# GCN dense stage: hidden-layer matmuls contracted over all 128 partitions with a zero-padded weight tile and zero-padded transposed input

A Trainium2 kernel in raw Bass, reviewed for correctness before it was run.

## The reference

~~~python
import numpy as np
import jax
import jax.numpy as jnp
def _softmax(x, axis=-1):
    return jax.nn.softmax(x, axis=axis)
def _gelu(x):
    return jax.nn.gelu(x, approximate=True)
def _silu(x):
    return jax.nn.silu(x)
def _sigmoid(x):
    return jax.nn.sigmoid(x)
def _layernorm(x, axis=-1, eps=1e-05):
    m = jnp.mean(x, axis=axis, keepdims=True)
    v = jnp.var(x, axis=axis, keepdims=True)
    return (x - m) / jnp.sqrt(v + eps)
def _scatter_add(tgt, idx, src, axis=0):
    return tgt.at[idx].add(src)
def _segment_sum(src, seg, n):
    return jax.ops.segment_sum(src, seg, n)
kernel_name = 'mk_gnn_resnorm_d2_gnn_r8_c67f00'
def setup_inputs(seed: int=0):
    np.random.seed(seed)
    _w = jnp.asarray
    def _rec_inputs():
        import jax
        import jax.numpy as jnp
        _gk = jax.random.key(seed)
        x = -0.000202 + 1 * jax.random.normal(jax.random.fold_in(_gk, 1), (12500, 64), jnp.float32)
        _s = jax.random.randint(jax.random.fold_in(_gk, 2), (100000,), 0, 12500, jnp.int32)
        _d = jax.random.randint(jax.random.fold_in(_gk, 3), (100000,), 0, 12500, jnp.int32)
        _loop = jnp.arange(12500, dtype=jnp.int32)
        src = jnp.concatenate([_s, _d, _loop])
        dst = jnp.concatenate([_d, _s, _loop])
        _o = jnp.argsort(dst, stable=True)
        src = src[_o]
        dst = dst[_o]
        return (x, src, dst)
    x, src, dst = _rec_inputs()
    def _L0_gnn_setup():
        import jax, jax.numpy as jnp
        import numpy as np
        N_NODES = 12500
        N_EDGES = 200000
        F_DIM = 64
        H_DIM = 256
        K_CLUSTERS = 64
        key = jax.random.key(seed)
        ks = jax.random.split(key, 9)
        X = jax.random.normal(ks[0], (N_NODES, F_DIM), dtype=jnp.float32)
        ei_feat = jax.random.randint(ks[1], (2, N_EDGES), 0, N_NODES, dtype=jnp.int64)
        batch = jnp.zeros((N_NODES,), dtype=jnp.int64)
        h2 = H_DIM // 2
        W_nuc = jax.random.normal(ks[2], (32, h2), dtype=jnp.float32) / np.sqrt(32.0)
        b_nuc = jnp.zeros((h2,), dtype=jnp.float32)
        W_surf = jax.random.normal(ks[3], (32, h2), dtype=jnp.float32) / np.sqrt(32.0)
        b_surf = jnp.zeros((h2,), dtype=jnp.float32)
        W_fuse = jax.random.normal(ks[4], (H_DIM, K_CLUSTERS), dtype=jnp.float32) / np.sqrt(float(H_DIM))
        b_fuse = jnp.zeros((K_CLUSTERS,), dtype=jnp.float32)
        return {'X': X, 'ei_feat': ei_feat, 'batch': batch, 'W_nuc': W_nuc, 'b_nuc': b_nuc, 'W_surf': W_surf, 'b_surf': b_surf, 'W_fuse': W_fuse, 'b_fuse': b_fuse}
    _L0_gnn_all = _L0_gnn_setup()
    _L0_gnn_in = {k: v for k, v in _L0_gnn_all.items() if k in ('W_nuc', 'b_nuc', 'W_surf', 'b_surf', 'W_fuse', 'b_fuse')}
    del _L0_gnn_all
    def _L1_gnn_setup():
        import jax, jax.numpy as jnp
        import numpy as np
        N, E = (12500, 200000)
        D_NODE, D_HID_M, D_OUT_M = (64, 128, 64)
        D_HID_U, D_OUT_U = (128, 64)
        def _glorot(key, shape):
            fan_in, fan_out = shape
            lim = (6.0 / (fan_in + fan_out)) ** 0.5
            return jax.random.uniform(key, shape, jnp.float32, -lim, lim)
        def _mlp3(x, W1, b1, W2, b2, W3, b3):
            h = jax.nn.relu(x @ W1 + b1)
            h = jax.nn.relu(h @ W2 + b2)
            return h @ W3 + b3
        key = jax.random.key(seed)
        ks = jax.random.split(key, 16)
        node_features = jax.random.normal(ks[0], (N, D_NODE), jnp.float32)
        edge_index = jax.random.randint(ks[1], (2, E), 0, N, jnp.int64)
        d_in_U = D_NODE + D_OUT_M
        return {'node_features': node_features, 'edge_index': edge_index, 'WM1': _glorot(ks[2], (D_NODE, D_HID_M)), 'bM1': jnp.zeros((D_HID_M,), jnp.float32), 'WM2': _glorot(ks[3], (D_HID_M, D_HID_M)), 'bM2': jnp.zeros((D_HID_M,), jnp.float32), 'WM3': _glorot(ks[4], (D_HID_M, D_OUT_M)), 'bM3': jnp.zeros((D_OUT_M,), jnp.float32), 'WU1': _glorot(ks[5], (d_in_U, D_HID_U)), 'bU1': jnp.zeros((D_HID_U,), jnp.float32), 'WU2': _glorot(ks[6], (D_HID_U, D_HID_U)), 'bU2': jnp.zeros((D_HID_U,), jnp.float32), 'WU3': _glorot(ks[7], (D_HID_U, D_OUT_U)), 'bU3': jnp.zeros((D_OUT_U,), jnp.float32)}
    _L1_gnn_all = _L1_gnn_setup()
    _L1_gnn_in = {k: v for k, v in _L1_gnn_all.items() if k in ('WM1', 'bM1', 'WM2', 'bM2', 'WM3', 'bM3', 'WU1', 'bU1', 'WU2', 'bU2', 'WU3', 'bU3')}
    del _L1_gnn_all
    return {'x': x, 'src': src, 'dst': dst, 'L0_gnn_W_nuc': _L0_gnn_in['W_nuc'], 'L0_gnn_b_nuc': _L0_gnn_in['b_nuc'], 'L0_gnn_W_surf': _L0_gnn_in['W_surf'], 'L0_gnn_b_surf': _L0_gnn_in['b_surf'], 'L0_gnn_W_fuse': _L0_gnn_in['W_fuse'], 'L0_gnn_b_fuse': _L0_gnn_in['b_fuse'], 'L1_gnn_WM1': _L1_gnn_in['WM1'], 'L1_gnn_bM1': _L1_gnn_in['bM1'], 'L1_gnn_WM2': _L1_gnn_in['WM2'], 'L1_gnn_bM2': _L1_gnn_in['bM2'], 'L1_gnn_WM3': _L1_gnn_in['WM3'], 'L1_gnn_bM3': _L1_gnn_in['bM3'], 'L1_gnn_WU1': _L1_gnn_in['WU1'], 'L1_gnn_bU1': _L1_gnn_in['bU1'], 'L1_gnn_WU2': _L1_gnn_in['WU2'], 'L1_gnn_bU2': _L1_gnn_in['bU2'], 'L1_gnn_WU3': _L1_gnn_in['WU3'], 'L1_gnn_bU3': _L1_gnn_in['bU3']}
def reference(x, src, dst, L0_gnn_W_nuc, L0_gnn_b_nuc, L0_gnn_W_surf, L0_gnn_b_surf, L0_gnn_W_fuse, L0_gnn_b_fuse, L1_gnn_WM1, L1_gnn_bM1, L1_gnn_WM2, L1_gnn_bM2, L1_gnn_WM3, L1_gnn_bM3, L1_gnn_WU1, L1_gnn_bU1, L1_gnn_WU2, L1_gnn_bU2, L1_gnn_WU3, L1_gnn_bU3):
    import jax
    import jax.numpy as jnp
    def _L0_gnn_ref(X, ei_feat, batch, W_nuc, b_nuc, W_surf, b_surf, W_fuse, b_fuse):
        import jax, jax.numpy as jnp
        import numpy as np
        N_NODES = 12500
        N_EDGES = 200000
        F_DIM = 64
        H_DIM = 256
        K_CLUSTERS = 64
        N = X.shape[0]
        loop = jnp.arange(N)
        src = jnp.concatenate([ei_feat[0], loop])
        dst = jnp.concatenate([ei_feat[1], loop])
        deg = jax.ops.segment_sum(jnp.ones(src.shape[0], X.dtype), dst, num_segments=N)
        dinv = jnp.where(deg > 0, jax.lax.rsqrt(jnp.maximum(deg, 1.0)), 0.0)
        norm = dinv[src] * dinv[dst]
        def gcn(h, W, b):
            m = (h @ W)[src] * norm[:, None]
            return jax.ops.segment_sum(m, dst, num_segments=N) + b
        h_nuc = jax.nn.elu(gcn(X[:, :32], W_nuc, b_nuc))
        h_surf = jax.nn.elu(gcn(X[:, 32:], W_surf, b_surf))
        h_fused = jnp.concatenate([h_nuc, h_surf], axis=1)
        return jax.nn.softmax(gcn(h_fused, W_fuse, b_fuse), axis=1)
    def _L1_gnn_ref(node_features, edge_index, WM1, bM1, WM2, bM2, WM3, bM3, WU1, bU1, WU2, bU2, WU3, bU3):
        import jax, jax.numpy as jnp
        import numpy as np
        N, E = (12500, 200000)
        D_NODE, D_HID_M, D_OUT_M = (64, 128, 64)
        D_HID_U, D_OUT_U = (128, 64)
        def _glorot(key, shape):
            fan_in, fan_out = shape
            lim = (6.0 / (fan_in + fan_out)) ** 0.5
            return jax.random.uniform(key, shape, jnp.float32, -lim, lim)
        def _mlp3(x, W1, b1, W2, b2, W3, b3):
            h = jax.nn.relu(x @ W1 + b1)
            h = jax.nn.relu(h @ W2 + b2)
            return h @ W3 + b3
        source, destination = (edge_index[0], edge_index[1])
        message = node_features[source]
        y = _mlp3(message, WM1, bM1, WM2, bM2, WM3, bM3)
        z = jax.ops.segment_sum(y, destination, num_segments=node_features.shape[0])
        return _mlp3(jnp.concatenate([node_features, z], axis=-1), WU1, bU1, WU2, bU2, WU3, bU3)
    edge_index = jnp.stack([src, dst])
    batch0 = jnp.zeros((12500,), jnp.int32)
    x = _layernorm(x + _L0_gnn_ref(x, edge_index, batch0, L0_gnn_W_nuc, L0_gnn_b_nuc, L0_gnn_W_surf, L0_gnn_b_surf, L0_gnn_W_fuse, L0_gnn_b_fuse), axis=-1)
    x = _layernorm(x + _L1_gnn_ref(x, edge_index, L1_gnn_WM1, L1_gnn_bM1, L1_gnn_WM2, L1_gnn_bM2, L1_gnn_WM3, L1_gnn_bM3, L1_gnn_WU1, L1_gnn_bU1, L1_gnn_WU2, L1_gnn_bU2, L1_gnn_WU3, L1_gnn_bU3), axis=-1)
    return x
_drawn_inputs = setup_inputs
def setup_inputs(seed=0):
    import zlib
    import numpy as np
    out = dict(_drawn_inputs(seed))
    spreads = {'L0_gnn_b_nuc': (0.0, 0.8),
     'L0_gnn_b_surf': (0.0, 0.8),
     'L0_gnn_b_fuse': (0.0, 2.0),
     'L1_gnn_bM1': (0.0, 0.1),
     'L1_gnn_bM2': (0.0, 0.1),
     'L1_gnn_bM3': (0.0, 0.1),
     'L1_gnn_bU1': (0.0, 0.273),
     'L1_gnn_bU2': (0.0, 0.1),
     'L1_gnn_bU3': (0.0, 0.1)}
    factors = {'L0_gnn_W_nuc': 8.0, 'L0_gnn_W_surf': 8.0, 'L0_gnn_W_fuse': 8.0}
    for name, (base, spread) in spreads.items():
        noise = np.random.default_rng([zlib.crc32(name.encode()), seed]).standard_normal(out[name].shape)
        drawn = base * np.exp(spread * noise) if base else spread * noise
        out[name] = jnp.asarray(drawn.astype(out[name].dtype))
    for name, factor in factors.items():
        out[name] = (out[name] * factor).astype(out[name].dtype)
    return out
~~~

## The kernel before

This version passed the check below.

Parts that the change does not touch are left out, as marked.

~~~python
from contextlib import ExitStack
import concourse.bass as bass
from concourse import mybir
ALU = mybir.AluOpType
ACT = mybir.ActivationFunctionType
F32 = mybir.dt.float32
F16 = mybir.dt.float16
BF16 = mybir.dt.bfloat16
F8 = mybir.dt.float8e4
I32 = mybir.dt.int32
U32 = mybir.dt.uint32
U8 = mybir.dt.uint8
AX = mybir.AxisListType.X
P = 128
NODES = 12500
EDGES = 212500
F = 64
H = 128
NB = -(-NODES // P)
LAST = NODES - (NB - 1) * P
TILES = 1664
WN = 4
WB = P // WN
NBW = -(-NB // 4) * 4
GROUPS = NBW * WB // P
GC = 5
KEYS = NB * WN
PAD_DST = 16383
SINK = PAD_DST + 1
SUMROWS = SINK + P
DP = 2 * P
NP = NB // 2
PW = 2 * WB
MAXCOUNT = 16
REACH = 12
NEAR = MAXCOUNT - (P - 1 - MAXCOUNT) // REACH
EXP1 = 1 << 23
FAR = float(1 << 22)
MIDDLE = (WN - 1) / 2
UB = 7
UNITS = NB // UB
UN = UB * P
MLP_BYTES = 4 * (UB * F + 4 * UN + 4 * UB)
GCN_BYTES = 4 * (UB * F + 7 * UN)
EPS = 1e-5
class Chain:
    def __init__(self, eng, sem, base=0):
        self.eng, self.sem, self.base, self.n = eng, sem, base, 0
    def link(self, ins):
        self.n += 1
        ins.then_inc(self.sem, 1)
        self.eng.wait_ge(self.sem, self.base + self.n)
def stagger(eng, stages, count):
    depth = max(k for k, _ in stages)
    early = (depth + 3) // 2 * 2
    def step(s, odd, low, high):
        for k, body in stages:
            if low <= k <= high:
                body(s - k, (odd - k) % 2)
    for s in range(early):
        step(s, s % 2, 0, s)
    with eng.Fori(early // 2, count // 2) as i:
        for odd in range(2):
            step(2 * i + odd, odd, 0, depth)
    for s in range(count, count + depth):
        step(s, s % 2, s - count + 1, depth)
def wait_apart(eng, *waits):
    for _, value in waits:
        eng.compute_val(value)
    eng.wait_ge(waits[0][0], 1)
    for sem, value in waits:
        eng.wait_ge(sem, value)
def wait_past(eng, sem, value):
    if not (isinstance(value, int) and value < 1):
        eng.wait_ge(sem, value)
def over(col):
    return col.unsqueeze(2).broadcast_to((P, col.shape[1], F))
def each(row, blocks):
    return row[:, :].unsqueeze(1).broadcast_to((P, blocks, F))
def build(nc, a, out):
    with ExitStack() as ctx:
        def sb(name, shape, dt):
            return ctx.enter_context(nc.sbuf_tensor(name, shape, dt))
        def sem(name):
            return ctx.enter_context(nc.semaphore(name))
        counts_dram = nc.dram_tensor("counts_dram", (NP, P, NB * DP), U8).ap()
        feat_dram = nc.dram_tensor("feat_dram", (NB * P, F), F32).ap()
        sum_dram = nc.dram_tensor("sum_dram", (SUMROWS, F), F32).ap()
        X = sb("X", [P, NB, F], F32)
        Hf = sb("Hf", [P, NB, F], F32)
        HL = sb("HL", [P, NB, 2 * F], F16)
        region = sb("region", [P, 3, NB * DP], U8)
        keyT = sb("keyT", [P, GROUPS * P], F32)
        loT = sb("loT", [P, GROUPS * P], F16)
        deg = sb("deg", [P, NBW], F32)
        dinv = sb("dinv", [P, NB], F32)
        stat = sb("stat", [P, 3, NB], F32)
        ident = sb("ident", [P, P], F32)
        ones = sb("ones", [P, P], F32)
        iota_k = sb("iota_k", [P, KEYS], F16)
        stack = sb("stack", [P, F], F32)
        scales = sb("scales", [P, 2], F32)
        tops = sb("tops", [P, UNITS], F32)
        soft = sb("soft", [P, 3, 2, F], F32)
        soft_sums = sb("soft_sums", [P, 3, 4, 2], F32)
        merge = sb("merge", [P, F], F32)
        flag = sb("flag", [1, 1], I32)
        w_fuse = sb("w_fuse", [P, 2, F], F32)
        w_gcn = sb("w_gcn", [F, 2 * H], F32)
        b_gcn = sb("b_gcn", [P, 2], F32)
        b_fuse = sb("b_fuse", [P, F], F32)
        wm1 = sb("wm1", [F, H], F32)
        wm2 = sb("wm2", [H, H], F32)
        wm3 = sb("wm3", [H, F], F32)
        wu1 = sb("wu1", [2 * F, H], F32)
        wu2 = sb("wu2", [H, H], F32)
        wu3 = sb("wu3", [H, F], F32)
        b_hid = sb("b_hid", [P, 4], F32)
        b_m3 = sb("b_m3", [P, F], F32)
        b_u3 = sb("b_u3", [P, F], F32)
        counts8 = [region[:, b, :].bitcast(F8).rearrange("p (h d) -> p h d", d=DP) for b in range(3)]
        flat = region[:, :, :].rearrange("p a b -> p (a b)")
        def scratch(at, n, dt):
            return flat[:, at:at + 4 * n].bitcast(dt)
        def share(*shapes, start=0):
            at, views = start, []
            for rows, *dims in shapes:
                n = 1
                for d in dims:
                    n *= d
                view = scratch(at, n, F32)[0:rows, :]
                if len(dims) == 2:
                    view = view.rearrange("p (a b) -> p a b", b=dims[1])
                views.append(view)
                at += 4 * n
            return views
        x_blocks = a["x_blocks"].rearrange("(j p) f -> p j f", p=P)
        feat_blocks = feat_dram.rearrange("(j p) f -> p j f", p=P)
        sum_blocks = sum_dram[0:NB * P, :].rearrange("(j p) f -> p j f", p=P)
        iota_i = Hf[:, 0:7, :].bitcast(I32).rearrange("p a b -> p (a b)")
        tri_i = Hf[:, 7:9, :].bitcast(I32).rearrange("p a b -> p (a b)")
        sel_i = Hf[:, 9:11, :].bitcast(I32).rearrange("p a b -> p (a b)")
        base_i = Hf[:, 11:12, 0:GROUPS].bitcast(I32).rearrange("p a b -> p (a b)")
        before = sb("before", [P, P], F32)
        first = sb("first", [P, GROUPS], F32)
        base = sb("base", [P, GROUPS], F32)
        trash = sb("trash", [P, 1], F32)
        LANES = 4
        iota_l = sb("iota_l", [P, P, LANES], F16)
        def prepare():
            loads = [(w_fuse[:, 0, :], a["W_fuse"][0:P, :]), (w_fuse[:, 1, :], a["W_fuse"][P:2 * P, :]),
                     (w_gcn[0:32, 0:H], a["W_nuc"]), (w_gcn[32:64, H:2 * H], a["W_surf"]),
                     (wm1[:, :], a["WM1"]), (wm2[:, :], a["WM2"]), (wm3[:, :], a["WM3"]),
                     (wu1[:, :], a["WU1"]), (wu2[:, :], a["WU2"]), (wu3[:, :], a["WU3"])]
            columns = [(b_gcn[:, 0:1], "b_nuc"), (b_gcn[:, 1:2], "b_surf"), (b_hid[:, 0:1], "bM1"),
                       (b_hid[:, 1:2], "bM2"), (b_hid[:, 2:3], "bU1"), (b_hid[:, 3:4], "bU2")]
            rows = [(b_fuse, "b_fuse"), (b_m3, "bM3"), (b_u3, "bU3")]
            CHUNKS = GROUPS // GC
            N = GC * P
            row_i = scratch(0, TILES, I32)
            row_f = scratch(4 * TILES, TILES, F32)
            below = scratch(8 * TILES, TILES // 2, F32).bitcast(BF16)
            at = 10 * TILES
            got = [scratch(at + c * 4 * 4 * N, 4 * N, I32).rearrange("p (g r e) -> p g r e", g=GC, r=4)
                   for c in range(2)]
            at += 32 * N
            rel = scratch(at, 2 * N, F32).rearrange("p (g r e) -> p g r e", g=GC, r=2)
            pen = scratch(at + 8 * N, 2 * N, F32).rearrange("p (g r e) -> p g r e", g=GC, r=2)
            low_i = scratch(at + 16 * N, 2 * N, I32).rearrange("p (g r e) -> p g r e", g=GC, r=2)
            low_half = scratch(at + 16 * N, 2 * N, F32).bitcast(mybir.dt.uint16) \
                .rearrange("p (g r e h) -> p g r e h", g=GC, r=2, h=2)[:, :, 0, :, 0]
            at += 24 * N
            select = scratch(at, 16 * P, F32).rearrange("p (k e) -> p k e", e=P)
            at += 64 * P
            masks = scratch(at, 2 * N, F32).bitcast(BF16).rearrange("p (k m) -> p k m", k=WN)
            code = Hf[:, 16:16 + 2 * 2 * GC, :].rearrange("p (c g a) b -> p c g (a b)", c=2, g=GC)
            parts = HL[:, :, :].rearrange("p a b -> p (a b)")
            same = parts[:, 0:REACH * N].bitcast(BF16).rearrange("p (t g e) -> p t g e", t=REACH, g=GC)
            code_16 = parts[:, REACH * N:(REACH + 1) * N].bitcast(mybir.dt.uint16) \
                .rearrange("p (g e) -> p g e", g=GC)
            with nc.psum_tensor("ps_key", [P, 2, 2, 512], F32) as ps_key, \
                    nc.psum_tensor("ps_win", [P, 512], F32) as ps_win, \
                    nc.psum_tensor("ps_deg", [P, 512], F32) as ps_deg, \
                    nc.psum_tensor("ps_bad", [P, 512], F32) as ps_bad, \
                    nc.sbuf_tensor("rows_below", [P, GROUPS], F32) as rows_below, \
                    nc.sbuf_tensor("win_deg", [P, GROUPS * WN], F32) as win_deg, \
                    nc.sbuf_tensor("ones_16", [P, 2], BF16) as ones_16, \
                    nc.sbuf_tensor("pairs", [P, GROUPS // GC], F32) as pairs, \
                    nc.sbuf_tensor("bad", [P, 3], F32) as bad, nc.sbuf_tensor("sums", [1, 4], F32) as sums, \
                    nc.sbuf_tensor("row_of", [P, GROUPS], U32) as row_of:
# ... lines 191 to 199 left out
                with nc.Block() as block:
# ... lines 201 to 214 left out
                    def _(pool):
# ... lines 216 to 221 left out
                        nc.gpsimd.iota(sel_i[:, 0:P], pattern=[[-1, P]], base=0,
                                       channel_multiplier=WN).then_inc(iotas_made, 1)
                        nc.gpsimd.memset(w_gcn[:, :], 0.0).then_inc(zeroed, 1)
                        nc.gpsimd.memset(ones[:, :], 1.0).then_inc(ones_made, 1)
                        nc.gpsimd.memset(ones_16[:, :], 1.0).then_inc(ones_made, 1)
# ... lines 227 to 382 left out
        def general_degrees():
# ... lines 384 to 391 left out
            with nc.psum_tensor("ps_all", [P, 512], F32) as ps_all:
# ... lines 393 to 451 left out
        def two_parts(tag, loaded):
            tops_made = sem("tops_made" + tag)
            worst, spread, powers, sent, hi_made, low_made, step_t = (
                sem(n + tag) for n in ("worst", "spread", "powers", "sent", "hi", "low", "step_t"))
            cuts = [(UB * 2 * k, UB * 2 * (k + 1)) for k in range(UNITS // 2)]
            with nc.psum_tensor("ps_max" + tag, [P, 512], F32) as ps_max, \
                    nc.psum_tensor("ps_pow" + tag, [P, 512], F32) as ps_pow, \
                    nc.sbuf_tensor("top" + tag, [P, 1], F32) as top, \
                    nc.sbuf_tensor("bits" + tag, [1, 5], I32) as bits:
                with nc.Block() as block:
# ... lines 462 to 480 left out
                    def _(dve):
                        chain = Chain(dve, step_t)
                        if not loaded:
                            for u in range(UNITS):
                                last = nc.vector.tensor_reduce(
                                    tops[:, u:u + 1], Hf[:, UB * u:UB * u + UB, :].rearrange("p a b -> p (a b)"), AX,
                                    ALU.max, apply_absolute_value=True)
                            last.then_inc(tops_made, 1)
# ... lines 489 to 521 left out
        class Finish:
            A, B = 3, 8
# ... lines 524 to 575 left out
        def first_sum():
            RING, HOTS, LAG, GAP = 3, 16, 8, 3
            SLOTS = PW - GAP
            BATCH = 16
            DUOS = PW // 2
            DVE_DUOS = [9, 25]
            BEHIND = 11
            ACT_DUOS = [k for k in range(DUOS) if k not in DVE_DUOS]
            with nc.psum_tensor("ps_cnt", [P, 2 * RING, 512], F32) as ps_cnt, \
                    nc.psum_tensor("ps_out", [P, 512], F32) as ps_out, \
                    nc.psum_tensor("ps_node", [P, 512], F32) as ps_node, \
                    nc.sbuf_tensor("hot_k", [P, HOTS, KEYS], BF16) as hot_k, \
                    nc.sbuf_tensor("hot_l", [P, 2, BATCH // LANES, P, LANES], BF16) as hot_l, \
                    nc.sbuf_tensor("win_lo", [P, PW], F16) as win_lo, \
                    nc.sbuf_tensor("win_key", [P, PW], F32) as win_key, \
                    nc.sbuf_tensor("sums_t", [P, DP], F32) as sums_t:
# ... lines 592 to 719 left out
        def later_sum(tag, finish, loaded):
            with nc.psum_tensor("ps_sum" + tag, [P, 3, 512], F32) as ps_sum, \
                    nc.psum_tensor("ps_node" + tag, [P, 3, 512], F32) as ps_node, \
                    nc.sbuf_tensor("sums_t" + tag, [P, 3, DP], F32) as sums_t:
# ... lines 724 to 777 left out
        def general_sum(tag, add):
            src_i = scratch(0, TILES, I32)
            own = []
            def sem(name):
                own.append(nc.alloc_semaphore(name=name))
# ... lines 783 to 786 left out
            with nc.psum_tensor("ps_dst" + tag, [P, 512], F32) as ps_dst, \
                    nc.psum_tensor("ps_rows" + tag, [P, 512], F32) as ps_rows, \
                    nc.sbuf_tensor("rows_in" + tag, [P, F], F32) as rows_in, \
                    nc.sbuf_tensor("rows_out" + tag, [P, F], F32) as rows_out, \
                    nc.sbuf_tensor("diag" + tag, [P, P], F32) as diag, \
                    nc.sbuf_tensor("same" + tag, [P, P], F32) as same, \
                    nc.sbuf_tensor("earlier" + tag, [P, P], F32) as earlier, \
                    nc.sbuf_tensor("cols" + tag, [P, 5], F32) as cols, \
                    nc.sbuf_tensor("src_col" + tag, [P, 1], U32) as src_col, \
                    nc.sbuf_tensor("to_col" + tag, [P, 1], U32) as to_col:
# ... lines 797 to 817 left out
                        def tile(t):
                            chain = Chain(dve, step_g, 6 * t)
                            dve.wait_ge(gathered, 16 * t)
                            dve.wait_ge(scattered, 16 * t)
                            dve.wait_ge(summed, t)
                            nc.vector.tensor_copy(src_col[:, :].bitcast(I32), src_i[:, bass.ds(t, 1)]) \
                                .then_inc(src_ready, 1)
                            chain.link(nc.vector.tensor_copy(cols[:, 0:1], dst_i[:, bass.ds(t, 1)]))
                            nc.vector.tensor_scalar(diag[:, :], ident[:, :], cols[:, 0:1], None,
                                                    ALU.mult).then_inc(diag_ready, 1)
                            dve.wait_ge(dst_spread, t + 1)
                            nc.vector.tensor_scalar(same[:, :], ps_dst[:, 0:P], cols[:, 0:1], None,
                                                    ALU.is_equal).then_inc(same_ready, 1)
                            dve.wait_ge(same_ready, t + 1)
                            chain.link(nc.vector.tensor_tensor(earlier[:, :], same[:, :], before[:, :], ALU.mult))
                            chain.link(nc.vector.tensor_reduce(cols[:, 1:2], earlier[:, :], AX, ALU.max))
                            chain.link(nc.vector.tensor_tensor(cols[:, 2:3], trash[:, :], cols[:, 0:1], ALU.subtract))
                            chain.link(nc.vector.tensor_tensor(cols[:, 3:4], cols[:, 2:3], cols[:, 1:2], ALU.mult))
                            chain.link(nc.vector.tensor_tensor(cols[:, 4:5], cols[:, 3:4], cols[:, 0:1], ALU.add))
                            nc.vector.tensor_copy(to_col[:, :], cols[:, 4:5]).then_inc(to_ready, 1)
                            assert chain.n == 6
                        tile(0)
                        with dve.Fori(1, TILES) as t:
                            tile(t)
                    @block.gpsimd
                    def _(pool):
                        def tile(t):
                            wait_apart(pool, (src_ready, t + 1), (summed, t))
                            nc.gpsimd.indirect_dma_start(
                                out=rows_in[:, :], out_offset=None, in_=feat_dram,
                                in_offset=bass.IndirectOffsetOnAxis(ap=src_col[:, :], axis=0)).then_inc(gathered, 16)
                            wait_apart(pool, (rows_ready, t + 1), (to_ready, t + 1), (scattered, 16 * t))
                            nc.gpsimd.indirect_dma_start(
                                out=sum_dram, out_offset=bass.IndirectOffsetOnAxis(ap=to_col[:, :], axis=0),
                                in_=rows_out[:, :], in_offset=None, compute_op=ALU.add).then_inc(scattered, 16)
                        tile(0)
                        with pool.Fori(1, TILES) as t:
                            tile(t)
                        pool.wait_ge(scattered, 16 * TILES)
                    @block.tensor
                    def _(pe):
                        def tile(t):
                            pe.wait_ge(diag_ready, t + 1)
                            nc.tensor.matmul(ps_dst[:, 0:P], ones[:, :], diag[:, :], start=True,
                                             stop=True).then_inc(dst_spread, 1)
                            pe.wait_ge(same_ready, t + 1)
                            pe.wait_ge(gathered, 16 * (t + 1))
                            pe.wait_ge(rows_ready, t)
                            nc.tensor.matmul(ps_rows[:, 0:F], same[:, :], rows_in[:, :], start=True,
                                             stop=True).then_inc(summed, 1)
                        tile(0)
                        with pe.Fori(1, TILES) as t:
                            tile(t)
                    @block.scalar
                    def _(act):
                        def tile(t):
                            act.wait_ge(summed, t + 1)
                            act.wait_ge(scattered, 16 * t)
                            nc.scalar.activation(rows_out[:, :], ps_rows[:, 0:F], ACT.Copy).then_inc(rows_ready, 1)
                        tile(0)
                        with act.Fori(1, TILES) as t:
                            tile(t)
                fetched, totalled = sem("fetched" + tag), sem("totalled" + tag)
                got = scratch(0, NB * F, F32).rearrange("p (j f) -> p j f", f=F)
                with nc.Block() as block:
                    @block.sync
                    def _(sp):
                        sp.dma_start(got if add else Hf[:, :, :], sum_blocks).then_inc(fetched, 16)
                        sp.wait_ge(fetched, 16)
                    @block.vector
                    def _(dve):
                        if add:
                            dve.wait_ge(fetched, 16)
                            nc.vector.tensor_tensor(Hf[:, :, :], Hf[:, :, :], got, ALU.add).then_inc(totalled, 1)
            nc.clear_and_free_semaphores(own)
            nc.all_engine_barrier()
        def gcn_dense():
            with nc.psum_tensor("ps_t", [P, 2, 512], F32) as ps_t, \
                    nc.psum_tensor("ps_h", [P, 2, 2, 512], F32) as ps_h, \
                    nc.psum_tensor("ps_f", [P, 512], F32) as ps_f:
                bufs = [share((P, UB, F), (F, UN), (P, 2, UN), (P, 2, UN), (P, 2, UN), start=c * GCN_BYTES)
                        for c in range(2)]
                agg, agg_t, neg, lin, hid = zip(*bufs)
                scaled, turned, copied, hidden = sem("d_scaled"), sem("d_turned"), sem("d_copied"), sem("d_hidden")
                neg_made, exp_made, lin_made = sem("neg_made"), sem("exp_made"), sem("lin_made")
                elu_made, fused, out_made = sem("elu_made"), sem("fused"), sem("fused_out")
                halves = ((0, 512), (512, UN))
                with nc.Block() as block:
                    @block.gpsimd
                    def _(pool):
                        def scale(u, c):
                            wait_past(pool, turned, u - 1)
                            nc.gpsimd.tensor_tensor(agg[c], Hf[:, bass.ds(UB * u, UB), :],
                                                    over(dinv[:, bass.ds(UB * u, UB)]),
                                                    ALU.mult).then_inc(scaled, 1)
                        stagger(pool, [(0, scale)], UNITS)
                    @block.vector
                    def _(dve):
                        def negative(u, c):
                            wait_past(dve, elu_made, 2 * u - 2)
                            for m in range(2):
                                dve.wait_ge(lin_made, 2 * u + m + 1)
                                nc.vector.tensor_scalar(neg[c][:, m, :], lin[c][:, m, :], 0.0, None,
                                                        ALU.min).then_inc(neg_made, 1)
                        def elu(u, c):
                            wait_past(dve, fused, u - 1)
                            for m in range(2):
                                dve.wait_ge(exp_made, 2 * u + m + 1)
                                nc.vector.scalar_tensor_tensor(hid[c][:, m, :], neg[c][:, m, :], -1.0,
                                                               lin[c][:, m, :], ALU.add,
                                                               ALU.max).then_inc(elu_made, 1)
                        def leave(u, c):
                            dve.wait_ge(fused, u + 1)
                            nc.vector.tensor_tensor(Hf[:, bass.ds(UB * u, UB), :],
                                                    ps_f[:, 0:UB * F].rearrange("p (j f) -> p j f", f=F),
                                                    over(dinv[:, bass.ds(UB * u, UB)]),
                                                    ALU.mult).then_inc(out_made, 1)
                            dve.wait_ge(out_made, u + 1)
                            nc.vector.tensor_reduce(
                                tops[:, bass.ds(u, 1)],
                                Hf[:, bass.ds(UB * u, UB), :].rearrange("p j f -> p (j f)"), AX, ALU.max,
                                apply_absolute_value=True)
                        stagger(dve, [(3, elu), (4, leave), (2, negative)], UNITS)
                    @block.tensor
                    def _(pe):
                        def turn(u, c):
                            wait_apart(pe, (scaled, u + 1), *([(copied, u)] if not isinstance(u, int) or u else []))
                            for k in range(UB):
                                mm = nc.tensor.transpose(ps_t[0:F, k // 4, k % 4 * P:k % 4 * P + P], agg[c][:, k, :],
                                                         ident[:, :])
                            mm.then_inc(turned, 1)
                        def hide(u, c):
                            pe.wait_ge(copied, u + 1)
                            for m in range(2):
                                wait_past(pe, lin_made, 2 * u - 1 + m)
                                for h, (lo, up) in enumerate(halves):
                                    mm = nc.tensor.matmul(ps_h[:, m, h, 0:up - lo], w_gcn[:, m * H:(m + 1) * H],
                                                          agg_t[c][:, lo:up], start=True, stop=True)
                                mm.then_inc(hidden, 1)
                        def fuse(u, c):
                            pe.wait_ge(elu_made, 2 * u + 2)
                            wait_past(pe, out_made, u)
                            for k in range(UB):
                                for m in range(2):
                                    mm = nc.tensor.matmul(ps_f[:, F * k:F * k + F], hid[c][:, m, P * k:P * k + P],
                                                          w_fuse[:, m, :], start=m == 0, stop=m == 1)
                            mm.then_inc(fused, 1)
                        stagger(pe, [(4, fuse), (0, turn), (1, hide)], UNITS)
                    @block.scalar
                    def _(act):
                        def copy(u, c):
                            act.wait_ge(turned, u + 1)
                            wait_past(act, hidden, 2 * u - 2)
                            nc.scalar.activation(agg_t[c], ps_t[0:F, :, :].rearrange("p a b -> p (a b)")[:, 0:UN],
                                                 ACT.Copy).then_inc(copied, 1)
                        def linear(u, c):
                            wait_past(act, elu_made, 2 * u - 2)
                            for m in range(2):
                                act.wait_ge(hidden, 2 * u + m + 1)
                                nc.scalar.activation(
                                    lin[c][:, m, :], ps_h[:, m, :, :].rearrange("p a b -> p (a b)")[:, 0:UN],
                                    ACT.Identity, bias=b_gcn[:, m:m + 1]).then_inc(lin_made, 1)
                        def exp(u, c):
                            for m in range(2):
                                act.wait_ge(neg_made, 2 * u + m + 1)
                                nc.scalar.activation(neg[c][:, m, :], neg[c][:, m, :], ACT.Exp).then_inc(exp_made, 1)
                        stagger(act, [(1, copy), (3, exp), (2, linear)], UNITS)
        def mlp(tag, width, w1, w2, w3, hb, b3, last):
            with nc.psum_tensor("ps_t" + tag, [P, 2, 512], F32) as ps_t, \
                    nc.psum_tensor("ps_1" + tag, [P, 2, 512], F32) as ps_1, \
                    nc.psum_tensor("ps_2" + tag, [P, 2, 512], F32) as ps_2, \
                    nc.psum_tensor("ps_3" + tag, [P, 512], F32) as ps_3:
                bufs = [share((P, UB, width), (width, UN), (P, UN), (P, UN), (P, UB, F), (P, 4, UB),
                              start=c * MLP_BYTES) for c in range(2)]
                into, into_t, hid_1, hid_2, res, sums = zip(*bufs)
                taken, kept, turned, copied = (sem(n + tag) for n in ("m_taken", "m_kept", "m_turned", "m_copied"))
                one, one_act, two, two_act = (sem(n + tag) for n in ("m_one", "m_one_act", "m_two", "m_two_act"))
                three, biased = (sem(n + tag) for n in ("m_three", "m_biased"))
                halves = ((0, 512), (512, UN))
                def layer(ps, w, src):
                    for c, (lo, up) in enumerate(halves):
                        mm = nc.tensor.matmul(ps[:, c, 0:up - lo], w[:, :], src[:, lo:up], start=True, stop=True)
                    return mm
                def whole(ps, rows=P):
                    return ps[0:rows, :, :].rearrange("p a b -> p (a b)")[:, 0:UN]
                def unit(t, u):
                    return t[:, bass.ds(UB * u, UB), :]
                if last:
                    centred, squared, var_made, std_made, finished, stored, step_l = (
                        sem("l_" + n) for n in ("centred", "squared", "var_made", "std_made", "finished", "stored",
                                                "step"))
                    step_v, step_r = sem("l_step_v"), sem("l_step_r")
                else:
                    var_made, std_made, step_l = sem("n_var_made"), sem("n_std_made"), sem("n_step")
                with nc.Block() as block:
                    @block.gpsimd
                    def _(pool):
                        def take(u, c):
                            wait_past(pool, turned, u - 1)
                            nc.gpsimd.tensor_copy(into[c][:, :, F:2 * F], unit(Hf, u))
                            nc.gpsimd.tensor_copy(into[c][:, :, 0:F], unit(X, u)).then_inc(taken, 1)
                        def keep(u, c):
                            pool.wait_ge(taken, u + 1)
                            nc.gpsimd.tensor_copy(unit(X, u), into[c]).then_inc(kept, 1)
                        stagger(pool, [(0, take if last else keep)], UNITS)
                    @block.tensor
                    def _(pe):
                        def turn(u, c):
                            wait_apart(pe, (taken, u + 1), *([(copied, u)] if not isinstance(u, int) or u else []))
                            for k in range(UB):
                                mm = nc.tensor.transpose(ps_t[0:width, k // 4, k % 4 * P:k % 4 * P + P],
                                                         into[c][:, k, :], ident[:, :])
                            mm.then_inc(turned, 1)
                        def first(u, c):
                            pe.wait_ge(copied, u + 1)
                            wait_past(pe, one_act, u)
                            layer(ps_1, w1, into_t[c]).then_inc(one, 1)
                        def second(u, c):
                            pe.wait_ge(one_act, u + 1)
                            wait_past(pe, two_act, u)
                            layer(ps_2, w2, hid_1[c]).then_inc(two, 1)
                        def third(u, c):
                            pe.wait_ge(two_act, u + 1)
                            wait_past(pe, biased, u)
                            for k in range(UB):
                                mm = nc.tensor.matmul(ps_3[:, F * k:F * k + F], hid_2[c][:, P * k:P * k + P], w3[:, :],
                                                      start=True, stop=True)
                            mm.then_inc(three, 1)
                        stagger(pe, [(4, third), (0, turn), (2, second), (1, first)], UNITS)
                    @block.scalar
                    def _(act):
                        def copy(u, c):
                            act.wait_ge(turned, u + 1)
                            wait_past(act, one, u - 1)
                            nc.scalar.activation(into_t[c], whole(ps_t, width), ACT.Copy).then_inc(copied, 1)
                        def relu(u, c):
                            act.wait_ge(one, u + 1)
# ... lines 1055 to 1068 left out
                    def _(dve):
                        def norm(u, c):
                            wait_past(dve, turned, u - 1)
                            wait_past(dve, kept, u - 1)
                            nc.vector.tensor_tensor(into[c], unit(X, u), over(stat[:, 1, bass.ds(UB * u, UB)]),
                                                    ALU.mult).then_inc(taken, 1)
                        def relu(u, c):
# ... lines 1076 to 1079 left out
                        def leave(u, c):
# ... lines 1081 to 1083 left out
                            to = res[c] if last else unit(Hf, u)
                            nc.vector.tensor_tensor(to, ps_3[:, 0:UB * F].rearrange("p (j f) -> p j f", f=F),
                                                    each(b3, UB), ALU.add).then_inc(biased, 1)
                            dve.wait_ge(biased, u + 1)
                            if not last:
# ... lines 1089 to 1117 left out
                    if last:
                        full = out[0:(NB - 1) * P, :].rearrange("(j p) f -> p j f", p=P)
                        @block.sync
                        def _(sp):
                            def store(u, blocks):
                                wait_apart(sp, (finished, u + 1))
                                sp.dma_start(full[:, bass.ds(UB * u, blocks), :],
                                             X[:, bass.ds(UB * u, blocks), :]).then_inc(stored, 16)
                            store(0, UB)
                            with sp.Fori(1, UNITS - 1) as u:
                                store(u, UB)
                            store(UNITS - 1, UB - 1)
                            sp.dma_start(out[(NB - 1) * P:NODES, :], X[0:LAST, NB - 1, :]).then_inc(stored, 16)
                            sp.wait_ge(stored, 16 * (UNITS + 1))
# ... lines 1132 to 1166 left out
WEIGHTS = ["L0_gnn_W_nuc", "L0_gnn_b_nuc", "L0_gnn_W_surf", "L0_gnn_b_surf", "L0_gnn_W_fuse", "L0_gnn_b_fuse",
           "L1_gnn_WM1", "L1_gnn_bM1", "L1_gnn_WM2", "L1_gnn_bM2", "L1_gnn_WM3", "L1_gnn_bM3",
           "L1_gnn_WU1", "L1_gnn_bU1", "L1_gnn_WU2", "L1_gnn_bU2", "L1_gnn_WU3", "L1_gnn_bU3"]
def kernel(**inputs):
# ... lines 1171 to 1191 left out
    aps = {n: nc.dram_tensor(n + "_in", v.shape, mybir.dt.from_np(v.dtype), kind="ExternalInput").ap()
           for n, v in arrays.items()}
    out = nc.dram_tensor("out_dram", (NODES, F), F32, kind="ExternalOutput").ap()
# ... lines 1195 to 1198 left out
~~~

## The change

The hidden-layer matmuls of `gcn_dense` contracted over the 64 feature rows only. This version widens `w_gcn` and the two `agg_t` buffers to 128 partitions and keeps rows 64 to 127 at zero, so that each matmul uses the full height of the array and gives the same sums. VectorE clears the upper half of both `agg_t` buffers once at the start of the block. A new semaphore, `padded`, holds TensorE back until both clears are done, and ScalarE still refreshes only the lower 64 rows for each unit.

~~~diff
--- before.py
+++ after.py
@@ -105,9 +105,9 @@
         soft_sums = sb("soft_sums", [P, 3, 4, 2], F32)
         merge = sb("merge", [P, F], F32)
         flag = sb("flag", [1, 1], I32)
         w_fuse = sb("w_fuse", [P, 2, F], F32)
-        w_gcn = sb("w_gcn", [F, 2 * H], F32)
+        w_gcn = sb("w_gcn", [P, 2 * H], F32)
         b_gcn = sb("b_gcn", [P, 2], F32)
         b_fuse = sb("b_fuse", [P, F], F32)
         wm1 = sb("wm1", [F, H], F32)
         wm2 = sb("wm2", [H, H], F32)
@@ -894,11 +894,12 @@
         def gcn_dense():
             with nc.psum_tensor("ps_t", [P, 2, 512], F32) as ps_t, \
                     nc.psum_tensor("ps_h", [P, 2, 2, 512], F32) as ps_h, \
                     nc.psum_tensor("ps_f", [P, 512], F32) as ps_f:
-                bufs = [share((P, UB, F), (F, UN), (P, 2, UN), (P, 2, UN), (P, 2, UN), start=c * GCN_BYTES)
+                bufs = [share((P, UB, F), (P, UN), (P, 2, UN), (P, 2, UN), (P, 2, UN), start=c * GCN_BYTES)
                         for c in range(2)]
                 agg, agg_t, neg, lin, hid = zip(*bufs)
+                padded = sem("padded")
                 scaled, turned, copied, hidden = sem("d_scaled"), sem("d_turned"), sem("d_copied"), sem("d_hidden")
                 neg_made, exp_made, lin_made = sem("neg_made"), sem("exp_made"), sem("lin_made")
                 elu_made, fused, out_made = sem("elu_made"), sem("fused"), sem("fused_out")
                 halves = ((0, 512), (512, UN))
@@ -912,8 +913,10 @@
                                                     ALU.mult).then_inc(scaled, 1)
                         stagger(pool, [(0, scale)], UNITS)
                     @block.vector
                     def _(dve):
+                        for c in range(2):
+                            nc.vector.memset(agg_t[c][F:P], 0.0).then_inc(padded, 1)
                         def negative(u, c):
                             wait_past(dve, elu_made, 2 * u - 2)
                             for m in range(2):
                                 dve.wait_ge(lin_made, 2 * u + m + 1)
@@ -961,15 +964,16 @@
                                 for m in range(2):
                                     mm = nc.tensor.matmul(ps_f[:, F * k:F * k + F], hid[c][:, m, P * k:P * k + P],
                                                           w_fuse[:, m, :], start=m == 0, stop=m == 1)
                             mm.then_inc(fused, 1)
+                        pe.wait_ge(padded, 2)
                         stagger(pe, [(4, fuse), (0, turn), (1, hide)], UNITS)
                     @block.scalar
                     def _(act):
                         def copy(u, c):
                             act.wait_ge(turned, u + 1)
                             wait_past(act, hidden, 2 * u - 2)
-                            nc.scalar.activation(agg_t[c], ps_t[0:F, :, :].rearrange("p a b -> p (a b)")[:, 0:UN],
+                            nc.scalar.activation(agg_t[c][0:F], ps_t[0:F, :, :].rearrange("p a b -> p (a b)")[:, 0:UN],
                                                  ACT.Copy).then_inc(copied, 1)
                         def linear(u, c):
                             wait_past(act, elu_made, 2 * u - 2)
                             for m in range(2):
~~~

## The check

The check is the build for the chip, then a run in the instruction-level simulator with its race detector on. The run must end, and the outputs must be finite and agree with the reference within bounds. The ways it can end:

A. it passes
B. a data race: two accesses to the same memory (SBUF, PSUM or DRAM) that nothing orders, a PSUM bank conflict among them
C. a semaphore race: a wait that different increments can meet, or an increment or clear that is not ordered with a wait and can change what the wait sees
D. deadlock or hang: instructions wait on each other for ever, whether the build finds the cycle, the simulator stops, or the run times out
E. NaN or inf turns up in an output or on the way
F. wrong values: finite, but they differ from the reference by more than the check allows
G. a read of memory that was never written or still holds another tile's data, or an access out of bounds
H. the build refuses the kernel: no space, an operand or instruction that the hardware rules do not allow, or a check of the builder such as low-precision accumulation
I. the chip stops the program with an error

## The review, before the run

**Rows 64 to 127 of `w_gcn`.** These rows are now read by `w_gcn[:, m * H:(m + 1) * H]`. The clear in `prepare` is `nc.gpsimd.memset(w_gcn[:, :], 0.0)`, which takes the whole tile and so grows with the new shape. The two weight loads still fill only `[0:32, 0:H]` and `[32:64, H:2 * H]`. No NaN is left in the padding.

**Rows 64 to 127 of `agg_t`.** `nc.vector.memset(agg_t[c][F:P], 0.0)` runs for c = 0 and c = 1. ScalarE writes `agg_t[c][0:F]` only, so the zeros last for all 14 units. No other buffer of the stage touches them. Per partition the sizes are agg 1792, agg_t 3584, and neg, lin and hid 7168 bytes each. These sum to 26880, which equals `GCN_BYTES`. The two sets end at 53760 of the 75264 bytes in `region`. `share` advances by `4 * n` whatever the row count, so no offset moved.

**Order of the clear against its readers.** VectorE increments `padded` twice, with no wait before it. TensorE executes `pe.wait_ge(padded, 2)` before `stagger`, and a value of 2 needs both clears. Every `hide` follows in TensorE's program order. ScalarE's first `copy` waits for `turned`, which TensorE raises only after that wait. The clear is therefore also ordered before the ScalarE writes, even if the detector ignored the partition split.

**Order of the clear against the previous block.** This is the place that deserves the least trust, because VectorE now writes `region` at block entry and earlier phases use `region` for counts. GpSimd already wrote there at entry: `scale` for u = 0 and u = 1 has no effective wait and fills bytes 0–1791 and 26880–28671. Those lie in count buffers 0 and 1, and the new clears (1792–5375 and 28672–32255) fall in the same two buffers. The stage also reads `Hf` on GpSimd without a wait, although VectorE may have written it, and a DMA that only SP waited for may have used `region`. The existing kernel therefore depends on the block boundary ordering all engines and on earlier DMAs being drained. VectorE gets the same ordering.

**Reuse inside the loop.** `copy` still waits `hidden` at 2u − 2, that is, both matmul halves of unit u − 2, before it overwrites `agg_t[c]`. The clear never repeats, so it adds no write-after-read hazard.

**Semaphores.** `padded` has one producer engine, one waiter, a total of 2 and no clear. No cycle arises, since the clears wait on nothing. `gcn_dense` uses untagged names, so one call is intended. What cannot be seen is whether one more semaphore overruns the pool, or whether the name is already taken. Counting the visible groups and estimating the rest gives about 170 names, of which `general_sum` frees its own.

**Shapes and hardware rules.** The matmul is K = 128, M = 128, N = 512 or 384, with each output inside one PSUM bank. PSUM use stays at 2 + 4 + 1 = 7 banks. The memset is fp32 in SBUF, 64 partitions from partition 64, a quadrant boundary. `agg_t[c][0:F]` matches the 64-row, 896-column PSUM source. A single index on a two-dimensional view is the same kind of partial indexing as `tile[:]`.

**SBUF space.** A tile with fewer partitions already reserves its bytes on all 128, so `[P, 2 * H]` costs the same 1024 bytes per partition as before.

**Numerics.** The extra products are 0 × 0 and both padded operands are finite. The fp32 sums are unchanged.

Chances: A 92%, B 2%, C 1%, D 0.5%, E 0.5%, F 0.5%, G 0.5%, H 2.5%, I 0.5%.
Forecast: A.

## The result

The version passed the check.

## An earlier try

An earlier version of this change failed with a data race:

~~~text
RaceCondition: Serialization hazard (Pool instruction with Q7 core 0 writing SBUF partitions 64-79 then Pool instruction with Q7 core 4 writing SBUF partitions 64-79): the earlier instruction is Pool instruction #40 and engine Pool is only synchronized with Pool instructions through #38 when the current instruction issues; two Q7 cores both reading, or both writing, the same 16 SBUF partitions at the same time can corrupt data and hang the Pool engine (seen on trn2 hardware). Make the Pool engine wait for the earlier instruction's completion before it issues the current one.
Earlier instruction:
I-6048 :  PL Memset out=[dt.float32@region_set+1211392:[[18816, 64], [1, 896]]] mode=Const constant=0  update:S[padded1]++1
Current instruction:
I-6049 :  PL TensorTensor out=[dt.float32@region_set:[[18816, 128], [1, 448]]] in=[dt.float32@Hf_set:[[6272, 128], [1, 448]], dt.float32@dinv_set:[[98, 128], [1, 7], [0, 64]]] op=AluOpType.mult  update:S[d_scaled]++1
~~~

From that version to this one:

~~~diff
--- before.py
+++ after.py
@@ -892,35 +892,36 @@
             nc.clear_and_free_semaphores(own)
             nc.all_engine_barrier()
         def gcn_dense():
             with nc.psum_tensor("ps_t", [P, 2, 512], F32) as ps_t, \
                     nc.psum_tensor("ps_h", [P, 2, 2, 512], F32) as ps_h, \
                     nc.psum_tensor("ps_f", [P, 512], F32) as ps_f:
                 bufs = [share((P, UB, F), (P, UN), (P, 2, UN), (P, 2, UN), (P, 2, UN), start=c * GCN_BYTES)
                         for c in range(2)]
                 agg, agg_t, neg, lin, hid = zip(*bufs)
+                padded = sem("padded")
                 scaled, turned, copied, hidden = sem("d_scaled"), sem("d_turned"), sem("d_copied"), sem("d_hidden")
                 neg_made, exp_made, lin_made = sem("neg_made"), sem("exp_made"), sem("lin_made")
                 elu_made, fused, out_made = sem("elu_made"), sem("fused"), sem("fused_out")
                 halves = ((0, 512), (512, UN))
                 with nc.Block() as block:
                     @block.gpsimd
                     def _(pool):
-                        for c in range(2):
-                            nc.gpsimd.memset(agg_t[c][F:P], 0.0).then_inc(sem(f"padded{c}"), 1)
                         def scale(u, c):
                             wait_past(pool, turned, u - 1)
                             nc.gpsimd.tensor_tensor(agg[c], Hf[:, bass.ds(UB * u, UB), :],
                                                     over(dinv[:, bass.ds(UB * u, UB)]),
                                                     ALU.mult).then_inc(scaled, 1)
                         stagger(pool, [(0, scale)], UNITS)
                     @block.vector
                     def _(dve):
+                        for c in range(2):
+                            nc.vector.memset(agg_t[c][F:P], 0.0).then_inc(padded, 1)
                         def negative(u, c):
                             wait_past(dve, elu_made, 2 * u - 2)
                             for m in range(2):
                                 dve.wait_ge(lin_made, 2 * u + m + 1)
                                 nc.vector.tensor_scalar(neg[c][:, m, :], lin[c][:, m, :], 0.0, None,
                                                         ALU.min).then_inc(neg_made, 1)
                         def elu(u, c):
                             wait_past(dve, fused, u - 1)
                             for m in range(2):
@@ -958,18 +959,19 @@
                                 mm.then_inc(hidden, 1)
                         def fuse(u, c):
                             pe.wait_ge(elu_made, 2 * u + 2)
                             wait_past(pe, out_made, u)
                             for k in range(UB):
                                 for m in range(2):
                                     mm = nc.tensor.matmul(ps_f[:, F * k:F * k + F], hid[c][:, m, P * k:P * k + P],
                                                           w_fuse[:, m, :], start=m == 0, stop=m == 1)
                             mm.then_inc(fused, 1)
+                        pe.wait_ge(padded, 2)
                         stagger(pe, [(4, fuse), (0, turn), (1, hide)], UNITS)
                     @block.scalar
                     def _(act):
                         def copy(u, c):
                             act.wait_ge(turned, u + 1)
                             wait_past(act, hidden, 2 * u - 2)
                             nc.scalar.activation(agg_t[c][0:F], ps_t[0:F, :, :].rearrange("p a b -> p (a b)")[:, 0:UN],
                                                  ACT.Copy).then_inc(copied, 1)
                         def linear(u, c):
~~~

## Which parts matter

Each of these was run through the same check:

- the change without its part at lines 916 to 916 (from `def negative(u, c):`) of the kernel before: deadlocked ("DeadlockException: Deadlock detected! / simulate(): machine quiescent with 19 timeline(s) still parked — deadlock: /   core 0 I-11197: parked on SemWait { wait: SyncWait { sync_type: semaphore, id: 153, ant_name: Some("d_turned"), wait_mode: sem_ge_reg, wait_value: None, wait_reg: Some("Pool_tmp_6056") }, receive_overhead_ns: 8 }")
- the change without its part at lines 965 to 965 (from `stagger(pe, [(4, fuse), (0, turn), (1, hide)], UNITS)`) of the kernel before: failed with a data race ("RaceCondition: Single-core race (core 0) / READ(region) without proper synchronization with prior op WRITE(region) which is DVE instruction #3862, but this READ is only synchronized with DVE instructions through #3861. / Prior Instruction I-6092 : DVE Memset out=[dt.float32@region_set+1204672:[[18816, 64], [1, 896]]] mode=Const constant=0  update:S[padded]++1")

## Why

The change adds new reads: rows 64 to 127 of `w_gcn` and of both `agg_t` buffers. Each read needs an earlier write and something that orders the two.

**The `agg_t` padding against the matmuls.** VectorE writes it with `nc.vector.memset(agg_t[c][F:P], 0.0).then_inc(padded, 1)`, once for each c. TensorE passes `pe.wait_ge(padded, 2)` before any transpose or matmul of the stage. Both increments come from these clears, so the value 2 means both are done.

The run without that wait decides that nothing else orders the pair. It failed with "READ(region) without proper synchronization with prior op WRITE(region)". The prior write is the memset at `region_set+1204672`. Row 64 starts at 64 × 18816 = 1204224 elements, and the remaining 448 elements are 1792 bytes, where `agg_t[0]` starts. The chain from `scaled` through `turned` and `copied` to `hide` runs over GpSimd, TensorE and ScalarE only, so VectorE's clear is not on it.

A wait for 1 would leave `agg_t[1]` without an order: `hide` for u = 1 waits only on `copied` and `lin_made`, both raised by ScalarE (not run).

**The clear and the wait as a pair.** In code order GpSimd's `scale` comes first, the VectorE clears next and TensorE's wait last. With the clears left out, nothing raises `padded`, so by the code TensorE stands at its wait before its first `turn`. GpSimd goes through u = 0 and u = 1 without a wait and at u = 2 needs `turned` at 1, which only TensorE raises. The deadlock message shows a wait on `d_turned` with a Pool register as its value; the entry for TensorE is not printed.

**Which engine clears.** The earlier try put the memsets on GpSimd and failed on a Pool pair. The earlier instruction is the memset at `region_set+1211392`: less 1204224 this is 7168 elements, or 28672 bytes, the start of `agg_t[1]`. The current one is a `TensorTensor` to the start of `region`, which is `agg[0]`.

The bytes do not overlap. The message reports Q7 core 0 and Q7 core 4 both writing partitions 64-79, one for an instruction that starts at partition 64 and one for an instruction over all 128. The Trainium skill's "GPSIMD Engine Reference" says that consecutive Pool instructions are no barrier between the cores. For ordinary compute that page gives 64–79 to core 4, so core 0's part in writing them rests on the message alone. Moving the clears to VectorE takes this pair away.

**The clear against earlier users of `region`.** VectorE waits on nothing before the clear. The passing run found no race there. In the run without the wait the reader was synchronised through VectorE instruction #3861, the one just before the memset, which agrees with the block boundary ordering earlier VectorE work.

**The weights.** `nc.gpsimd.memset(w_gcn[:, :], 0.0)` covers the whole tile, so it widened with the declaration. A clear limited to the first F rows would have left the new rows unwritten, which the simulator fills with NaN (not run).

**Reuse and sums.** ScalarE writes `agg_t[c][0:F]` only, and the buffer offsets are unchanged because `share` advances by `4 * n` whatever the row count. The padding therefore stays zero for all 14 units, and each padded product is 0 × 0.

The evidence does not settle whether the earlier try would also have raced at the matmul, since it had no wait on its `padded0` and `padded1` and stopped at the Pool hazard first.

## On a chip

No run on a chip is shown, so results there and any change in speed from the 128-row contraction are open. The Pool hazard that stopped the earlier try is described in its tool message as seen on trn2 hardware; this version has no GpSimd memset in that place, which rests on the code.

## The review in hindsight

The forecast was right. The deciding step was "TensorE executes `pe.wait_ge(padded, 2)` before `stagger`, and a value of 2 needs both clears", together with the remark that "the clears wait on nothing". The two runs with a part left out show that both the wait and the clears are needed: without the wait the read races with the clear, and without the clears the program deadlocks. That the clears wait on nothing rests on the code and the passing run.

The place given the least trust was the clear at block entry against the previous block. It was closed by inference: the existing kernel already needed the block boundary to order its engines. The passing run agrees, and the message that names VectorE instruction #3861 points the same way.

The count of about 170 semaphore names was an estimate; only the build settled that they fit.

One thing was not examined: why the clear sits on VectorE. The same clear on GpSimd, directly in front of `scale`, fails although the bytes are disjoint. This does not touch the forecast for this version, but it is the slip nearest to the code.

## What to carry to other kernels

When an operand is widened with constant padding, list the engine that writes the padding and check that the reader is ordered after that write, by a wait on that engine, a chain of waits that starts from it after the write, or a block boundary: a chain of waits through other engines did not cover it here. Check that every wait added for the padding has its increments, since a missing producer stopped the whole stage. On GpSimd, compare the partition ranges of instructions with no wait between them as well as their bytes: one that starts at partition 64 followed by one over all 128 was reported as a race although the bytes were disjoint.
